# A change to a kernel

A Trainium2 kernel in Tile for eight cores. Each change is traced through the code before it is run; then its result is given, and at the end why.

## The reference

~~~python
import numpy as np
import jax
import jax.numpy as jnp
def _softmax(x, axis=-1):
    return jax.nn.softmax(x, axis=axis)
def _gelu(x):
    return jax.nn.gelu(x, approximate=True)
def _silu(x):
    return jax.nn.silu(x)
def _sigmoid(x):
    return jax.nn.sigmoid(x)
def _layernorm(x, axis=-1, eps=1e-05):
    m = jnp.mean(x, axis=axis, keepdims=True)
    v = jnp.var(x, axis=axis, keepdims=True)
    return (x - m) / jnp.sqrt(v + eps)
def _scatter_add(tgt, idx, src, axis=0):
    return tgt.at[idx].add(src)
def _segment_sum(src, seg, n):
    return jax.ops.segment_sum(src, seg, n)
kernel_name = 'mk_recurrent_d1_jaxref_r4_265dea'
def setup_float32(seed: int=0):
    np.random.seed(seed)
    _w = jnp.asarray
    def _L0_attn_setup():
        import jax, jax.numpy as jnp
        import numpy as np
        HEADS = 16
        def fenwick_mask(T):
            m = np.zeros((T, T), dtype=bool)
            for i in range(T):
                j = i + 1
                while j <= T:
                    m[i, j - 1] = True
                    j += j & -j
                step = 1
                while i - step >= 0:
                    m[i, i - step] = True
                    step *= 2
            m &= np.tril(np.ones((T, T), dtype=bool))
            return jnp.asarray(m)
        key = jax.random.key(0)
        ks = jax.random.split(key, 4)
        B, T, C = (2, 512, 256)
        x = jax.random.normal(ks[0], (B, T, C), dtype=jnp.float32)
        W_qkv = jax.random.normal(ks[1], (C, 3 * C), dtype=jnp.float32) * C ** (-0.5)
        b_qkv = jnp.zeros((3 * C,), dtype=jnp.float32)
        W_proj = jax.random.normal(ks[2], (C, C), dtype=jnp.float32) * C ** (-0.5)
        b_proj = jnp.zeros((C,), dtype=jnp.float32)
        return {'x': x, 'W_qkv': W_qkv, 'b_qkv': b_qkv, 'W_proj': W_proj, 'b_proj': b_proj}
    _L0_attn_in = _L0_attn_setup()
    def _L0_ffn_setup():
        import jax, jax.numpy as jnp
        import numpy as np
        DIM = 256
        HID = 256
        N_ROUTED = 7
        N_SHARED = 1
        TOP_K = 2
        B, S = (4, 512)
        key = jax.random.key(0)
        ks = jax.random.split(key, 8)
        sc = 0.02
        return {'x': jax.random.normal(ks[0], (B, S, DIM), jnp.float32), 'gate_w': jax.random.normal(ks[1], (N_ROUTED, DIM), jnp.float32) * sc, 'expert_bias': jnp.zeros((N_ROUTED,), jnp.float32), 'sw1': jax.random.normal(ks[2], (DIM, HID), jnp.float32) * sc, 'sb1': jnp.zeros((HID,), jnp.float32), 'sw2': jax.random.normal(ks[3], (HID, DIM), jnp.float32) * sc, 'sb2': jnp.zeros((DIM,), jnp.float32), 'rw1': jax.random.normal(ks[4], (N_ROUTED, DIM, HID), jnp.float32) * sc, 'rb1': jnp.zeros((N_ROUTED, HID), jnp.float32), 'rw2': jax.random.normal(ks[5], (N_ROUTED, HID, DIM), jnp.float32) * sc, 'rb2': jnp.zeros((N_ROUTED, DIM), jnp.float32)}
    _L0_ffn_in = _L0_ffn_setup()
    _d = {'L0_attn_x': _L0_attn_in['x'], 'L0_attn_W_qkv': _L0_attn_in['W_qkv'], 'L0_attn_b_qkv': _L0_attn_in['b_qkv'], 'L0_attn_W_proj': _L0_attn_in['W_proj'], 'L0_attn_b_proj': _L0_attn_in['b_proj'], 'L0_ffn_gate_w': _L0_ffn_in['gate_w'], 'L0_ffn_expert_bias': _L0_ffn_in['expert_bias'], 'L0_ffn_sw1': _L0_ffn_in['sw1'], 'L0_ffn_sb1': _L0_ffn_in['sb1'], 'L0_ffn_sw2': _L0_ffn_in['sw2'], 'L0_ffn_sb2': _L0_ffn_in['sb2'], 'L0_ffn_rw1': _L0_ffn_in['rw1'], 'L0_ffn_rb1': _L0_ffn_in['rb1'], 'L0_ffn_rw2': _L0_ffn_in['rw2'], 'L0_ffn_rb2': _L0_ffn_in['rb2']}
    _x0 = _d['L0_attn_x']
    _d['L0_attn_x'] = jax.random.normal(jax.random.fold_in(jax.random.key(0), 1), (8, 512, 256), dtype=_x0.dtype)
    del _x0
    return _d
def reference_float32(L0_attn_x, L0_attn_W_qkv, L0_attn_b_qkv, L0_attn_W_proj, L0_attn_b_proj, L0_ffn_gate_w, L0_ffn_expert_bias, L0_ffn_sw1, L0_ffn_sb1, L0_ffn_sw2, L0_ffn_sb2, L0_ffn_rw1, L0_ffn_rb1, L0_ffn_rw2, L0_ffn_rb2):
    def _L0_attn_ref(x, W_qkv, b_qkv, W_proj, b_proj):
        import jax, jax.numpy as jnp
        import numpy as np
        HEADS = 16
        def fenwick_mask(T):
            m = np.zeros((T, T), dtype=bool)
            for i in range(T):
                j = i + 1
                while j <= T:
                    m[i, j - 1] = True
                    j += j & -j
                step = 1
                while i - step >= 0:
                    m[i, i - step] = True
                    step *= 2
            m &= np.tril(np.ones((T, T), dtype=bool))
            return jnp.asarray(m)
        B, T, C = x.shape
        H = HEADS
        Dh = C // H
        scale = Dh ** (-0.5)
        qkv = (x @ W_qkv + b_qkv).reshape(B, T, 3, H, Dh)
        qkv = jnp.transpose(qkv, (2, 0, 3, 1, 4))
        q, k, v = (qkv[0], qkv[1], qkv[2])
        attn = jnp.einsum('bhtd,bhsd->bhts', q, k) * scale
        mask = fenwick_mask(T)
        attn = jnp.where(mask[None, None], attn, -jnp.inf)
        attn = jax.nn.softmax(attn, axis=-1)
        out = jnp.einsum('bhts,bhsd->bhtd', attn, v)
        out = jnp.transpose(out, (0, 2, 1, 3)).reshape(B, T, C)
        return out @ W_proj + b_proj
    def _L0_ffn_ref(x, gate_w, expert_bias, sw1, sb1, sw2, sb2, rw1, rb1, rw2, rb2):
        import jax, jax.numpy as jnp
        import numpy as np
        DIM = 256
        HID = 256
        N_ROUTED = 7
        N_SHARED = 1
        TOP_K = 2
        B, S = (4, 512)
        b, s, d = x.shape
        xf = x.reshape(-1, d)
        sh = jax.nn.gelu(xf @ sw1 + sb1, approximate=False) @ sw2 + sb2
        sh = sh / N_SHARED
        logits = xf @ gate_w.T + jax.lax.stop_gradient(expert_bias)
        topv, topi = jax.lax.top_k(logits, TOP_K)
        w = jax.nn.softmax(topv, axis=-1)
        combine = jnp.sum(jax.nn.one_hot(topi, N_ROUTED, dtype=xf.dtype) * w[..., None], axis=1)
        h = jax.nn.gelu(jnp.einsum('td,edh->eth', xf, rw1) + rb1[:, None, :], approximate=False)
        out_e = jnp.einsum('eth,ehd->etd', h, rw2) + rb2[:, None, :]
        routed = jnp.einsum('te,etd->td', combine, out_e)
        return (sh + routed).reshape(b, s, d)
    x = L0_attn_x
    xn = _layernorm(x, axis=-1)
    s = _L0_attn_ref(xn, L0_attn_W_qkv, L0_attn_b_qkv, L0_attn_W_proj, L0_attn_b_proj)
    g = _silu(_L0_ffn_ref(xn, L0_ffn_gate_w, L0_ffn_expert_bias, L0_ffn_sw1, L0_ffn_sb1, L0_ffn_sw2, L0_ffn_sb2, L0_ffn_rw1, L0_ffn_rb1, L0_ffn_rw2, L0_ffn_rb2))
    x = x + s * g
    return x
_drawn_inputs = setup_float32
def setup_float32(seed=0):
    import zlib
    import numpy as np
    out = dict(_drawn_inputs(seed))
    spreads = {'L0_attn_b_qkv': (0.0, 0.8),
     'L0_attn_b_proj': (0.0, 0.8),
     'L0_ffn_expert_bias': (0.0, 0.699),
     'L0_ffn_sb1': (0.0, 0.8),
     'L0_ffn_sb2': (0.0, 0.307),
     'L0_ffn_rb1': (0.0, 0.8),
     'L0_ffn_rb2': (0.0, 0.451)}
    factors = {'L0_ffn_gate_w': 3.374,
     'L0_ffn_sw1': 4.221,
     'L0_ffn_sw2': 3.936,
     'L0_ffn_rw1': 5.871,
     'L0_ffn_rw2': 5.484}
    for name, (base, spread) in spreads.items():
        noise = np.random.default_rng([zlib.crc32(name.encode()), seed]).standard_normal(out[name].shape)
        drawn = base * np.exp(spread * noise) if base else spread * noise
        out[name] = jnp.asarray(drawn.astype(out[name].dtype))
    for name, factor in factors.items():
        out[name] = (out[name] * factor).astype(out[name].dtype)
    return out
def setup_inputs():
    return {k: jnp.asarray(v).astype(jnp.bfloat16) for k, v in setup_float32(0).items()}
def reference(**inputs):
    out = reference_float32(**{k: v.astype(jnp.float32) for k, v in inputs.items()})
    return jax.tree.map(lambda v: v.astype(jnp.bfloat16), out)
~~~

## The kernel

This version passes the check below.

~~~python
import concourse.bass as bass
import concourse.tile as tile
from concourse import mybir
from concourse.libnrt import (
    PhysicalAddress,
    get_dma_mask_from_physical,
    logical_to_physical_core_id,
)
from concourse.masks import make_identity
F32 = mybir.dt.float32
BF16 = mybir.dt.bfloat16
AF = mybir.ActivationFunctionType
ALU = mybir.AluOpType
AX = mybir.AxisListType
PSUM = bass.MemoryType.PSUM
DRAM = bass.MemoryType.DRAM
DIAGS = [0, 1, 2, 4, 8, 16, 32, 64, 128, 256]
ND = 10
NEG = -1.0e30
POOL_PRODUCTS = [(0, 0), (1, 9), (1, 0), (1, 1)]
def input_shard_spec():
    return {"L0_attn_x": (("core_a", "core_b", "hbm"), None, None)}
def kernel(tc: tile.TileContext, ins: dict, outs: list) -> None:
    nc = tc.nc
    V, A, P, T, S = nc.vector, nc.scalar, nc.gpsimd, nc.tensor, nc.sync
    x_d = ins["L0_attn_x"]
    wqkv_d, bqkv_d = ins["L0_attn_W_qkv"], ins["L0_attn_b_qkv"]
    wp_d, bp_d = ins["L0_attn_W_proj"], ins["L0_attn_b_proj"]
    gate_d, eb_d = ins["L0_ffn_gate_w"], ins["L0_ffn_expert_bias"]
    sw1_d, sb1_d = ins["L0_ffn_sw1"], ins["L0_ffn_sb1"]
    sw2_d, sb2_d = ins["L0_ffn_sw2"], ins["L0_ffn_sb2"]
    rw1_d, rb1_d = ins["L0_ffn_rw1"], ins["L0_ffn_rb1"]
    rw2_d, rb2_d = ins["L0_ffn_rw2"], ins["L0_ffn_rb2"]
    out_d = outs[0]
    with (
        tc.tile_pool(name="const", bufs=1) as cp,
        tc.tile_pool(name="work", bufs=1) as wp,
        tc.tile_pool(name="rot", bufs=2) as rp,
        tc.tile_pool(name="dram", bufs=1, space=DRAM) as dp,
        tc.tile_pool(name="psg", bufs=3, space=PSUM) as pg,
        tc.tile_pool(name="psh", bufs=3, space=PSUM) as ph,
        tc.tile_pool(name="pso", bufs=2, space=PSUM) as po,
        tc.manual_schedule(
            engines={
                mybir.EngineType.Activation,
                mybir.EngineType.DVE,
                mybir.EngineType.Pool,
                mybir.EngineType.SP,
                mybir.EngineType.PE,
            }
        ),
    ):
        x = wp.tile([128, 4, 256], BF16, name="x")
        xv = x_d[0].rearrange("(b p) c -> p b c", p=128)
        grow = cp.tile([14, 128], BF16, name="grow")
        rows = cp.tile([20, 128], BF16, name="rows")
        wqkv = cp.tile([128, 2, 768], BF16, name="wqkv")
        wqkv_v = wqkv_d.rearrange("(k p) n -> p k n", p=128)
        w1 = cp.tile([128, 16, 256], BF16, name="w1")
        w2 = cp.tile([128, 16, 256], BF16, name="w2")
        wpr = cp.tile([128, 2, 256], BF16, name="wpr")
        bvb = cp.tile([128, 2], BF16, name="bvb")
        rw1v = rw1_d.rearrange("e (k p) h -> p (e k) h", p=128)
        rw2v = rw2_d.rearrange("e (k p) h -> p (e k) h", p=128)
        S.dma_start(out=x[:, 0:2], in_=xv[:, 0:2])
        S.dma_start(out=x[:, 2:4], in_=xv[:, 2:4])
        S.dma_start(out=grow[:], in_=gate_d.rearrange("e (k p) -> (e k) p", p=128))
        S.dma_start(out=wqkv[:, 0], in_=wqkv_v[:, 0])
        S.dma_start(out=wqkv[:, 1], in_=wqkv_v[:, 1])
        v_dr = dp.tile([544, 256], BF16, name="v_dr")
        warm = cp.tile([128, 512], BF16, name="warm")
        V.memset(warm[:], 0.0)
        S.dma_start(out=v_dr[0:32], in_=warm[0:32, 0:256])
        S.dma_start(out=rows[0:4], in_=bqkv_d[0:512].rearrange("(r p) -> r p", p=128))
        S.dma_start(out=w1[:, 14:16], in_=sw1_d.rearrange("(k p) h -> p k h", p=128))
        S.dma_start(out=w1[:, 0:6], in_=rw1v[:, 0:6])
        S.dma_start(out=w1[:, 6:14], in_=rw1v[:, 6:14])
        S.dma_start(out=w2[:, 14:16], in_=sw2_d.rearrange("(k p) h -> p k h", p=128))
        with nc.allow_non_contiguous_dma("256 bias elements"):
            for a in range(2):
                S.dma_start(
                    out=bvb[:, a : a + 1],
                    in_=bqkv_d[512:768].rearrange("(h a d o) -> a d h o", a=2, d=8, o=1)[a],
                )
        for a in range(2):
            S.dma_start(
                out=wpr[:, a], in_=wp_d.rearrange("(h a d) c -> a d h c", a=2, d=8)[a]
            )
        b2 = cp.tile([128, 256], BF16, name="b2")
        bp = cp.tile([128, 256], BF16, name="bp")
        S.dma_start(out=bp[:], in_=bp_d[:].partition_broadcast(128))
        S.dma_start(out=w2[:, 0:6], in_=rw2v[:, 0:6])
        ident = cp.tile([128, 128], BF16, name="ident")
        V.memset(ident[:], 0.0)
        P.affine_select(
            out=ident[:],
            in_=ident[:],
            pattern=[[-1, 128]],
            compare_op=ALU.not_equal,
            fill=1.0,
            base=0,
            channel_multiplier=1,
        )
        ident = ident[:]
        ebias = cp.tile([128, 7], BF16, name="ebias")
        P.dma_start(out=ebias[:], in_=eb_d[:].partition_broadcast(128))
        P.dma_start(out=rows[4:18], in_=rb1_d.rearrange("e (k p) -> (e k) p", p=128))
        P.dma_start(out=rows[18:20], in_=sb1_d[:].rearrange("(k p) -> k p", p=128))
        eps = cp.tile([128, 1], F32, name="eps")
        V.memset(eps[:], 1e-5)
        dummy = cp.tile([128, 1], F32, name="dummy")
        A.activation(out=dummy[:], in_=eps[:], func=AF.Sqrt)
        ones = cp.tile([128, 128], BF16, name="ones")
        V.memset(ones[:], 1.0)
        kT = wp.tile([128, 2, 768], BF16, name="kT")
        V.memset(kT[:, :, 0:256], 0.0)
        vs = wp.tile([128, 8, 4, 256], BF16, name="vs")
        V.memset(vs[0:64, 7, 0, :], 0.0)
        V.memset(b2[:], 0.0)
        L = wp.tile([128, 4, 8], F32, name="L")
        comb = wp.tile([128, 4, 8], BF16, name="comb")
        V.memset(L[:], NEG)
        combT = wp.tile([128, 512], BF16, name="combT")
        V.memset(combT[:], 0.0)
        V.memset(comb[:], 1.0)
        warm_ps = ph.tile([128, 512], F32, name="warm_ps", tag="h")
        for _ in range(5):
            T.matmul(warm_ps[:], lhsT=warm[:, 0:128], rhs=warm[:], start=True, stop=True)
        hsel = cp.tile([128, 8], BF16, name="hsel")
        P.memset(hsel[:], 1.0)
        P.affine_select(
            out=hsel[:], in_=hsel[:], pattern=[[-16, 8]], compare_op=ALU.is_ge,
            fill=0.0, base=0, channel_multiplier=1,
        )
        P.affine_select(
            out=hsel[:], in_=hsel[:], pattern=[[16, 8]], compare_op=ALU.is_ge,
            fill=0.0, base=15, channel_multiplier=-1,
        )
        maskn = cp.tile([128, 2, ND, 16], BF16, name="maskn")
        V.memset(maskn[:], 0.0)
        for i, d in enumerate(DIAGS):
            if d == 0:
                continue
            if d >= 128:
                P.memset(maskn[:, 0 : (2 if d == 256 else 1), i], NEG)
            else:
                P.affine_select(
                    out=maskn[:, 0, i],
                    in_=maskn[:, 0, i],
                    pattern=[[0, 16]],
                    compare_op=ALU.is_ge,
                    fill=NEG,
                    base=-d,
                    channel_multiplier=1,
                )
        stats = wp.tile([128, 4, 6], F32, name="stats")
        mv = wp.tile([128, 4, 2], F32, name="mv")
        rstd = wp.tile([128, 4], F32, name="rstd")
        xn = wp.tile([128, 4, 256], BF16, name="xn")
        xT = wp.tile([128, 2, 512], BF16, name="xT")
        xnT = wp.tile([128, 2, 512], BF16, name="xnT")
        cols = cp.tile([128, 20], F32, name="cols")
        gT = cp.tile([128, 7, 2], BF16, name="gT")
        bv = cp.tile([128, 2], F32, name="bv")
        xT_ps = po.tile([128, 2, 512], BF16, name="xT_ps", tag="f")
        for b in range(4):
            for k in range(2):
                T.transpose(
                    xT_ps[:, k, b * 128 : (b + 1) * 128], x[:, b, k * 128 : (k + 1) * 128], ident
                )
        g_ps = po.tile([128, 14], BF16, name="g_ps", tag="f")
        T.transpose(g_ps[:], grow[:], ident[0:14, 0:14])
        T.matmul(warm_ps[:], lhsT=warm[:, 0:128], rhs=warm[:], start=True, stop=True)
        rsd = [slice(0, 2), slice(2, 4)]
        def root(g):
            A.activation(out=rstd[:, rsd[g]], in_=mv[:, rsd[g], 1], func=AF.Sqrt, bias=eps[:])
        def normalize(b):
            V.tensor_scalar(
                out=xn[:, b],
                in0=x[:, b],
                scalar1=mv[:, b, 0:1],
                scalar2=rstd[:, b : b + 1],
                op0=ALU.subtract,
                op1=ALU.mult,
            )
        def invert(g):
            V.reciprocal(out=rstd[:, rsd[g]], in_=rstd[:, rsd[g]])
        xnT_g = []
        def transpose_xn(b):
            if b % 2 == 0:
                xnT_ps = pg.tile([128, 2, 256], BF16, name="xnT_ps", tag="g")
                xnT_g.append(xnT_ps)
            for k in range(2):
                T.transpose(
                    xnT_g[-1][:, k, b % 2 * 128 : (b % 2 + 1) * 128],
                    xn[:, b, k * 128 : (k + 1) * 128],
                    ident,
                )
        m16 = wp.tile([128, 1], F32, name="m16")
        junk = wp.tile([128, 256], BF16, name="junk")
        A.activation(out=junk[:], in_=x[:, 3], func=AF.Copy, scale=1.0 / 4096, accum_out=m16[:])
        V.bn_stats(out=stats[:, 0], in_=x[:, 0])
        V.bn_stats(out=stats[:, 1], in_=x[:, 1])
        V.bn_aggr(out=mv[:, 0], in_=stats[:, 0])
        V.bn_aggr(out=mv[:, 1], in_=stats[:, 1])
        root(0)
        A.activation(
            out=junk[:],
            in_=x[:, 3],
            func=AF.Square,
            bias=m16[:],
            scale=-1.0 / 16,
            accum_out=mv[:, 3, 1:2],
        )
        V.bn_stats(out=stats[:, 2], in_=x[:, 2])
        V.bn_aggr(out=mv[:, 2], in_=stats[:, 2])
        V.tensor_scalar(
            out=mv[:, 3, 0:1], in0=m16[:], scalar1=16.0, scalar2=None, op0=ALU.mult
        )
        invert(0)
        normalize(0)
        normalize(1)
        root(1)
        invert(1)
        normalize(2)
        A.copy(out=gT[:].rearrange("p e k -> p (e k)"), in_=g_ps[:])
        for k in range(2):
            A.copy(out=xT[:, k], in_=xT_ps[:, k])
        transpose_xn(0)
        transpose_xn(1)
        cs_ps = ph.tile([128, 7], F32, name="cs_ps", tag="h")
        for k in range(2):
            T.matmul(cs_ps[:], lhsT=ones[:], rhs=gT[:, :, k], start=k == 0, stop=k == 1)
        cols_ps = ph.tile([128, 20], BF16, name="cols_ps", tag="h")
        T.transpose(cols_ps[:], rows[:], ident[0:20, 0:20])
        transpose_xn(2)
        V.tensor_copy(out=xnT[:, :, 0:256], in_=xnT_g[0][:])
        normalize(3)
        cs = wp.tile([128, 7], F32, name="cs")
        A.copy(out=cs[:], in_=cs_ps[:])
        A.activation(out=dummy[:], in_=eps[:], func=AF.Gelu)
        lg = wp.tile([128, 4, 7], F32, name="lg")
        r1 = wp.tile([128, 4, 7], F32, name="r1")
        r2 = wp.tile([128, 4, 7], F32, name="r2")
        m8 = wp.tile([128, 4, 8], F32, name="m8")
        mr = wp.tile([128, 4], F32, name="mr")
        th = wp.tile([128, 4], F32, name="th")
        wt = wp.tile([128, 4], F32, name="wt")
        bc47 = lambda ap: ap.unsqueeze(2).to_broadcast([128, 4, 7])
        P.tensor_tensor(out=mr[:], in0=mv[:, :, 0], in1=rstd[:], op=ALU.mult)
        P.tensor_tensor(
            out=r2[:], in0=cs[:].unsqueeze(1).to_broadcast([128, 4, 7]), in1=bc47(mr[:]), op=ALU.mult
        )
        P.tensor_tensor(
            out=r2[:],
            in0=ebias[:].unsqueeze(1).to_broadcast([128, 4, 7]),
            in1=r2[:],
            op=ALU.subtract,
        )
        lg_ps = po.tile([128, 4, 7], F32, name="lg_ps", tag="f")
        for b in range(4):
            for k in range(2):
                T.matmul(
                    lg_ps[:, b],
                    lhsT=xT[:, k, b * 128 : (b + 1) * 128],
                    rhs=gT[:, :, k],
                    start=k == 0,
                    stop=k == 1,
                )
        V.tensor_copy(out=lg[:], in_=lg_ps[:])
        V.tensor_copy(out=cols[:], in_=cols_ps[:])
        P.tensor_tensor(out=r1[:], in0=lg[:], in1=bc47(rstd[:]), op=ALU.mult)
        P.tensor_tensor(out=L[:, :, 0:7], in0=r1[:], in1=r2[:], op=ALU.add)
        P.dma_start(out=b2[0:7], in_=rb2_d[:, :])
        P.dma_start(out=b2[7:8], in_=sb2_d[:].rearrange("(o c) -> o c", o=1))
        qT = wp.tile([128, 2, 512], BF16, name="qT")
        def project_v(h, between=None):
            ps = ph.tile([128, 2, 256], F32, name="v_ps", tag="h")
            for j in range(2):
                b = h * 2 + j
                if j and between:
                    between()
                for k in range(2):
                    T.matmul(
                        ps[:, j],
                        lhsT=xnT[:, k, b * 128 : (b + 1) * 128],
                        rhs=wqkv[:, k, 512:768],
                        start=k == 0,
                        stop=k == 1,
                    )
            return ps
        def keep_v(h, ps):
            A.copy(
                out=vs[:, 0, h * 2 : h * 2 + 2].rearrange("p j (d h) -> p j d h", h=16),
                in_=ps[:].rearrange("p j (h d) -> p j d h", d=16),
            )
        def project_qk(which, h, between=None):
            first = which == h == 0
            ps = (ph if first else pg).tile(
                [128, 2, 256], F32, name="qk_ps", tag="h" if first else "g"
            )
            for a in range(2):
                for k in range(2):
                    c0 = which * 256 + a * 128
                    T.matmul(
                        ps[:, a],
                        lhsT=wqkv[:, k, c0 : c0 + 128],
                        rhs=xnT[:, k, h * 256 : (h + 1) * 256],
                        start=k == 0,
                        stop=k == 1,
                    )
            for a in range(2):
                bcol = cols[:, which * 2 + a : 1 + which * 2 + a]
                if which == 0:
                    A.activation(
                        out=qT[:, a, h * 256 : (h + 1) * 256],
                        in_=ps[:, a],
                        func=AF.Identity,
                        bias=bcol,
                    )
                    if a == 0 and between:
                        between()
                else:
                    V.tensor_scalar(
                        out=kT[:, a, (h + 1) * 256 : (h + 2) * 256],
                        in0=ps[:, a],
                        scalar1=bcol,
                        scalar2=None,
                        op0=ALU.add,
                    )
        v0 = project_v(0, lambda: transpose_xn(3))
        V.tensor_copy(out=xnT[:, :, 256:512], in_=xnT_g[1][:])
        for b in range(4):
            V.max(out=m8[:, b], in_=L[:, b])
        V.tensor_tensor(out=th[:], in0=m8[:, :, 0], in1=m8[:, :, 1], op=ALU.subtract)
        V.tensor_tensor(out=r1[:], in0=L[:, :, 0:7], in1=bc47(m8[:, :, 0]), op=ALU.is_ge)
        V.tensor_tensor(out=r2[:], in0=L[:, :, 0:7], in1=bc47(m8[:, :, 1]), op=ALU.is_ge)
        def routing_weights():
            A.activation(out=th[:], in_=th[:], func=AF.Tanh, scale=0.5)
            P.tensor_scalar(
                out=wt[:], in0=th[:], scalar1=-0.5, scalar2=0.5, op0=ALU.mult, op1=ALU.add
            )
            P.tensor_tensor(out=r1[:], in0=r1[:], in1=bc47(th[:]), op=ALU.mult)
            P.tensor_tensor(out=r2[:], in0=r2[:], in1=bc47(wt[:]), op=ALU.mult)
            P.tensor_tensor(out=comb[:, :, 0:7], in0=r1[:], in1=r2[:], op=ALU.add)
        project_qk(0, 0, routing_weights)
        project_qk(1, 0)
        P.tensor_copy(out=bv[:], in_=bvb[:])
        keep_v(0, v0)
        project_qk(0, 1)
        project_qk(1, 1)
        keep_v(1, project_v(1))
        def shift_v(i):
            d = DIAGS[i]
            if d <= 32:
                S.dma_start(
                    out=vs[:, i],
                    in_=v_dr[32 - d : 544 - d].rearrange("(b p) c -> p b c", p=128),
                )
            else:
                S.dma_start(out=vs[d:128, i], in_=vs[0 : 128 - d, 0])
                S.dma_start(out=vs[0:d, i, 1:4], in_=vs[128 - d : 128, 0, 0:3])
        sc = []
        for g in range(2):
            sc_g = pg.tile([128, 2, ND, 16], F32, name="sc", tag="g")
            sc.append(sc_g)
        T.matmul(
            sc[0][:].rearrange("p b d h -> p (b d h)"),
            lhsT=ident,
            rhs=maskn[:].rearrange("p b d h -> p (b d h)"),
            start=True,
            stop=False,
            skip_group_check=True,
        )
        prods = {}
        def product(g, i):
            d = DIAGS[i]
            lo = max(g * 256, d // 128 * 128)
            hi = (g + 1) * 256
            on_pool = (g, i) in POOL_PRODUCTS
            pr = rp.tile([128, 2, 256], BF16, name="pr", tag="prp" if on_pool else "pr", bufs=8)
            (P if on_pool else V).tensor_tensor(
                out=pr[:, :, 0 : hi - lo],
                in0=qT[:, :, lo:hi],
                in1=kT[:, :, 256 + lo - d : 256 + hi - d],
                op=ALU.mult,
            )
            prods[g, i] = pr, lo, hi
        def score(g, i):
            if (g, i) not in prods:
                product(g, i)
            pr, lo, hi = prods[g, i]
            for b in range(lo // 128, hi // 128):
                for a in range(2):
                    T.matmul(
                        sc[g][:, b - g * 2, i, a * 8 : (a + 1) * 8],
                        lhsT=pr[:, a, b * 128 - lo : (b + 1) * 128 - lo],
                        rhs=hsel[:],
                        start=g > 0,
                        stop=True,
                        skip_group_check=True,
                    )
        hT = wp.tile([128, 8, 2, 512], BF16, name="hT")
        bc = wp.tile([128, 7, 512], BF16, name="bc")
        def first_layer(e, j, act=True, keep=False):
            ps = (pg if keep else ph).tile(
                [128, 512], F32, name="h_ps", tag="g" if keep else "h"
            )
            for k in range(2):
                T.matmul(
                    ps[:],
                    lhsT=w1[:, 2 * e + k, j * 128 : (j + 1) * 128],
                    rhs=xnT[:, k],
                    start=k == 0,
                    stop=k == 1,
                )
            if act:
                activate(e, j, ps)
            return ps
        def activate(e, j, ps):
            bcol = 18 if e == 7 else 4 + 2 * e
            A.activation(
                out=hT[:, e, j], in_=ps[:], func=AF.Gelu, bias=cols[:, bcol + j : bcol + j + 1]
            )
        def gate(e, engine):
            engine.tensor_tensor(
                out=hT[:, e],
                in0=hT[:, e],
                in1=bc[:, e].unsqueeze(1).to_broadcast([128, 2, 512]),
                op=ALU.mult,
            )
        sxs = []
        def before_exp(g):
            mx = rp.tile([128, 2, 16], F32, name="mx", tag="mx")
            V.tensor_reduce(
                out=mx[:], in_=sc[g][:].rearrange("p b d h -> p b h d"), axis=AX.X, op=ALU.max
            )
            sx = rp.tile([128, 2, ND, 16], F32, name="sx", tag="sx")
            V.tensor_tensor(
                out=sx[:],
                in0=sc[g][:],
                in1=mx[:].unsqueeze(2).to_broadcast([128, 2, ND, 16]),
                op=ALU.subtract,
            )
            sxs.append(sx)
        for i in POOL_PRODUCTS:
            product(*i)
        cT_ps = po.tile([8, 512], BF16, name="cT_ps", tag="f")
        comb_dr = dp.tile([7, 512], BF16, name="comb_dr")
        for h in range(2):
            S.dma_start(
                out=v_dr[32 + h * 256 : 288 + h * 256].rearrange("(b p) c -> p b c", p=128),
                in_=vs[:, 0, h * 2 : h * 2 + 2],
            )
        for b in range(4):
            T.transpose(cT_ps[:, b * 128 : (b + 1) * 128], comb[:, b], ident)
        A.copy(out=combT[0:8], in_=cT_ps[:])
        S.dma_start(out=comb_dr[:], in_=combT[0:7])
        shift_v(7)
        def load_bc(lo, hi):
            S.dma_start(
                out=bc[:, lo:hi].rearrange("p e t -> p (e t)"),
                in_=comb_dr[lo:hi].rearrange("e t -> (e t)").partition_broadcast(128),
            )
        first_layer(7, 0)
        first_layer(7, 1)
        load_bc(0, 2)
        shift_v(1)
        shift_v(2)
        shift_v(3)
        load_bc(2, 4)
        shift_v(4)
        shift_v(5)
        shift_v(6)
        load_bc(4, 7)
        S.dma_start(out=w2[:, 6:14], in_=rw2v[:, 6:14])
        first_layer(0, 0)
        for g in range(2):
            for i in (1, 2, 3, 4, 5, 6, 7, 8):
                if (g, i) not in POOL_PRODUCTS:
                    product(g, i)
        for i in (1, 2, 3, 0):
            score(0, i)
        first_layer(0, 1)
        for i in (4, 5, 6):
            score(0, i)
        first_layer(1, 0)
        score(0, 7)
        score(0, 8)
        before_exp(0)
        score(1, 9)
        first_layer(1, 1)
        for i in (2, 3, 4, 0):
            score(1, i)
        for i in (5, 6, 1, 7, 8):
            score(1, i)
        before_exp(1)
        late0 = first_layer(2, 0, False)
        late = first_layer(2, 1, False)
        gate(0, P)
        gate(1, P)
        wn = wp.tile([128, 4, ND, 16], BF16, name="wn")
        exs = []
        for g in range(2):
            ex = rp.tile([128, 2, ND, 16], BF16, name="ex", tag="ex")
            A.activation(out=ex[:], in_=sxs[g][:], func=AF.Exp, scale=0.25)
            exs.append(ex)
        activate(2, 0, late0)
        activate(2, 1, late)
        gate(2, P)
        def after_exp():
            sm = [rp.tile([128, 2, 16], F32, name="sm", tag="sm") for _ in exs]
            for g in range(2):
                V.tensor_reduce(
                    out=sm[g][:],
                    in_=exs[g][:].rearrange("p b d h -> p b h d"),
                    axis=AX.X,
                    op=ALU.add,
                )
            rs = [rp.tile([128, 2, 16], BF16, name="rs", tag="rs") for _ in exs]
            for g in range(2):
                with nc.allow_low_precision("factors of bf16 weights"):
                    V.reciprocal(out=rs[g][:], in_=sm[g][:])
            for g in range(2):
                V.tensor_tensor(
                    out=wn[:, g * 2 : g * 2 + 2],
                    in0=exs[g][:],
                    in1=rs[g][:].unsqueeze(2).to_broadcast([128, 2, ND, 16]),
                    op=ALU.mult,
                )
        av_all = []
        avT = wp.tile([128, 2, 512], BF16, name="avT")
        tsls = [slice(b * 128, (b + 1) * 128) for b in range(4)]
        def far_values(b):
            fp = rp.tile([128, 2, 256], BF16, name="fp", tag="fp")
            for n, back in enumerate((1, 2)):
                P.tensor_tensor(
                    out=fp[:, n].rearrange("p (d h) -> p d h", h=16),
                    in0=vs[:, 0, b - back].rearrange("p (d h) -> p d h", h=16),
                    in1=wn[:, b, 8 + n].unsqueeze(1).to_broadcast([128, 16, 16]),
                    op=ALU.mult,
                )
            terms[b].extend([fp[:, 0], fp[:, 1]])
        def near_values(b, i0):
            i1 = i0 + 4
            if i0 == 0:
                prods[b] = rp.tile([128, ND, 256], BF16, name="prod", tag="prod", bufs=4)
            prod = prods[b]
            v4 = lambda ap: ap.rearrange("p i (d h) -> p i d h", h=16)
            V.tensor_tensor(
                out=v4(prod[:, i0:i1]),
                in0=v4(vs[:, i0:i1, b]),
                in1=wn[:, b, i0:i1].unsqueeze(2).to_broadcast([128, 4, 16, 16]),
                op=ALU.mult,
            )
        terms = {b: [] for b in range(4)}
        def add_values(b):
            prod = prods[b]
            V.tensor_tensor(out=prod[:, 0:4], in0=prod[:, 0:4], in1=prod[:, 4:8], op=ALU.add)
            terms[b] = [prod[:, i] for i in range(4)] + terms[b]
        def add_pairs(b):
            prod = prods[b]
            V.tensor_tensor(out=prod[:, 0:2], in0=prod[:, 0:2], in1=prod[:, 2:4], op=ALU.add)
            del terms[b][2:4]
        def far_products(b):
            prod = prods[b]
            for i, back in ((8, 1), (9, 2)):
                if b >= back:
                    terms[b].append(prod[:, i])
                    V.tensor_tensor(
                        out=prod[:, i].rearrange("p (d h) -> p d h", h=16),
                        in0=vs[:, 0, b - back].rearrange("p (d h) -> p d h", h=16),
                        in1=wn[:, b, i].unsqueeze(1).to_broadcast([128, 16, 16]),
                        op=ALU.mult,
                    )
        def sum_values(b):
            ps = (ph if b else pg).tile(
                [128, 2, 128], F32, name="av_ps", tag="h" if b else "g"
            )
            for a in range(2):
                for n, term in enumerate(terms[b]):
                    T.matmul(
                        ps[:, a],
                        lhsT=term[:, a * 128 : (a + 1) * 128],
                        rhs=ident,
                        start=n == 0,
                        stop=n == len(terms[b]) - 1,
                    )
            av_all.append(ps)
        def keep_sums(b):
            for a in range(2):
                A.activation(
                    out=avT[:, a, tsls[b]], in_=av_all[b][:, a], func=AF.Identity, bias=bv[:, a : a + 1]
                )
        s_banks = []
        def seed(n):
            A.copy(
                out=s_banks[n][:].rearrange("p (j c) -> p j c", j=2),
                in_=bp[:].unsqueeze(1).to_broadcast([128, 2, 256]),
            )
        def s_part(b):
            return s_banks[b % 2][:, b // 2 * 256 : (b // 2 + 1) * 256]
        def project_out(b):
            for a in range(2):
                T.matmul(
                    s_part(b),
                    lhsT=avT[:, a, tsls[b]],
                    rhs=wpr[:, a],
                    start=False,
                    stop=a == 1,
                    skip_group_check=True,
                )
        o = wp.tile([128, 4, 256], BF16, name="o")
        every = wp.tile([128, 4, 8, 256], BF16, name="every")
        f_all = []
        def open_second(h):
            f_ps = po.tile([128, 2, 256], F32, name="f_ps", tag="f")
            f_all.append(f_ps)
            for j in range(2):
                T.matmul(
                    f_ps[:, j],
                    lhsT=combT[:, tsls[h + 2 * j]],
                    rhs=b2[:],
                    start=j == 0,
                    stop=False,
                    skip_group_check=True,
                )
        def second_layer(experts, blocks):
            for e in experts:
                for b in blocks:
                    for j in range(2):
                        T.matmul(
                            f_all[b % 2][:, b // 2],
                            lhsT=hT[:, e, j, tsls[b]],
                            rhs=w2[:, 2 * e + j],
                            start=False,
                            stop=e == 4 and j == 1,
                            skip_group_check=True,
                        )
        def finish_block(b, between=None, parts=1):
            gl = rp.tile([128, 256], F32, name="gl", tag="gl")
            sg = rp.tile([128, 256], BF16, name="sg", tag="sg")
            n = 256 // parts
            cols_of = [slice(i * n, (i + 1) * n) for i in range(parts)]
            for c in cols_of:
                A.activation(out=gl[:, c], in_=f_all[b % 2][:, b // 2, c], func=AF.Silu)
            for c in cols_of:
                V.tensor_tensor(out=sg[:, c], in0=s_part(b)[:, c], in1=gl[:, c], op=ALU.mult)
            if between:
                between()
            for c in cols_of:
                V.tensor_tensor(out=o[:, b, c], in0=sg[:, c], in1=x[:, b, c], op=ALU.add)
        every_block = range(4)
        open_second(0)
        open_second(1)
        second_layer((7,), every_block)
        for j in range(2):
            s_banks.append(first_layer(3, j, keep=True))
        second_layer((0,), every_block)
        first_layer(4, 0)
        after_exp()
        for b in range(4):
            near_values(b, 0)
        near_values(0, 4)
        near_values(1, 4)
        add_values(0)
        far_products(1)
        add_pairs(0)
        add_values(1)
        gate(3, P)
        second_layer((1,), (0,))
        first_layer(4, 1)
        gate(4, P)
        second_layer((1,), (1,))
        seed(0)
        first_layer(5, 0)
        second_layer((1,), (2,))
        first_layer(5, 1)
        second_layer((1,), (3,))
        first_layer(6, 0)
        first_layer(6, 1)
        sum_values(0)
        keep_sums(0)
        A.activation(out=dummy[:], in_=eps[:], func=AF.Silu)
        second_layer((2,), every_block)
        far_values(2)
        far_values(3)
        gate(5, V)
        add_pairs(1)
        gate(6, V)
        sum_values(1)
        keep_sums(1)
        second_layer((3, 5, 6, 4), (0,))
        project_out(0)
        near_values(2, 4)
        near_values(3, 4)
        add_values(2)
        finish_block(0, lambda: add_pairs(2))
        add_values(3)
        seed(1)
        second_layer((3, 5, 6, 4), (1,))
        project_out(1)
        sum_values(2)
        finish_block(1, lambda: add_pairs(3))
        keep_sums(2)
        second_layer((3, 5, 6, 4), (2,))
        project_out(2)
        finish_block(2)
        second_layer((3,), (3,))
        sum_values(3)
        keep_sums(3)
        second_layer((5, 6, 4), (3,))
        project_out(3)
        finish_block(3, parts=2)
        out_v = out_d.rearrange("r (b p) c -> b p r c", p=128)
        with tc.collective(
            replica_groups=[list(range(8))], shared_outs=[every[:]], sems=4
        ) as cc:
            for arm in tc.SwitchCoreId([mybir.EngineType.Pool, mybir.EngineType.SP], n=128):
                rank = arm.logical % 8
                lead = logical_to_physical_core_id(
                    arm.logical - rank, arm.node_id_4, trn_type="TRN2"
                )
                pa = PhysicalAddress.from_phys(lead)
                if rank == 0:
                    cc.wait_entry_barrier(synchronizes=[every[:]])
                for b in range(4):
                    if rank:
                        cc.remote_dma(
                            every[:, b, rank],
                            o[:, b],
                            remote_sem=cc.sems[b],
                            pid=pa.pnc,
                            routing_id=pa.rid,
                            dma_engine_mask=get_dma_mask_from_physical(arm.pa.phys, lead),
                        )
                    else:
                        total = 0
                        for r in range(1, 8):
                            src = logical_to_physical_core_id(
                                arm.logical + r, arm.node_id_4, trn_type="TRN2"
                            )
                            total += get_dma_mask_from_physical(src, lead).bit_count()
                        S.dma_start(out=out_v[b, :, 0], in_=o[:, b])
                        cc.wait_inc(cc.sems[b], total, acquire=[every[:, b]])
                        S.dma_start(out=out_v[b, :, 1:8], in_=every[:, b, 1:8])
~~~

## The check

Each version is built for the chip and then run in the instruction-level simulator with its race detector on. The run must end, and the outputs must be finite and agree with the reference within bounds. A version can fail by a data race, a semaphore race, a deadlock, NaN or inf, wrong values, a read of memory that it has not written, or a refusal by the build. The simulator fills memory that was never written with NaN and refuses most reads of bytes that still belong to an earlier tile. Tile gives a tile its slot at its first write; tiles of one tag take their slots in the order in which the code first writes them, while other ready work may be reordered; a deadlock over slots is found when the kernel is built.

## Change 1, to the kernel above

~~~diff
--- before.py
+++ after.py
@@ -89,6 +89,9 @@
         b2 = cp.tile([128, 256], BF16, name="b2")
         bp = cp.tile([128, 256], BF16, name="bp")
         S.dma_start(out=bp[:], in_=bp_d[:].partition_broadcast(128))
+        for b in range(4):
+            S.dma_start(out=b2[b:28:4], in_=rb2_d[:, :])
+        S.dma_start(out=b2[28:32], in_=sb2_d[:].partition_broadcast(4))
         S.dma_start(out=w2[:, 0:6], in_=rw2v[:, 0:6])
         ident = cp.tile([128, 128], BF16, name="ident")
         V.memset(ident[:], 0.0)
@@ -118,10 +121,19 @@
         V.memset(vs[0:64, 7, 0, :], 0.0)
         V.memset(b2[:], 0.0)
         L = wp.tile([128, 4, 8], F32, name="L")
-        comb = wp.tile([128, 4, 8], BF16, name="comb")
+        comb = wp.tile([128, 8, 4], BF16, name="comb")
         V.memset(L[:], NEG)
-        combT = wp.tile([128, 512], BF16, name="combT")
-        V.memset(combT[:], 0.0)
+        combT = wp.tile([32, 128], BF16, name="combT")
+        combB = wp.tile([128, 4, 128], BF16, name="combB")
+        V.memset(combB[:], 0.0)
+        bsel = cp.tile([32, 4], BF16, name="bsel")
+        with nc.allow_low_precision("zeros and ones"):
+            V.tensor_reduce(
+                out=bsel[:],
+                in_=ident[0:32, 0:32].rearrange("p (e b) -> p b e", b=4),
+                axis=AX.X,
+                op=ALU.add,
+            )
         V.memset(comb[:], 1.0)
         warm_ps = ph.tile([128, 512], F32, name="warm_ps", tag="h")
         for _ in range(5):
@@ -271,8 +283,6 @@
         V.tensor_copy(out=cols[:], in_=cols_ps[:])
         P.tensor_tensor(out=r1[:], in0=lg[:], in1=bc47(rstd[:]), op=ALU.mult)
         P.tensor_tensor(out=L[:, :, 0:7], in0=r1[:], in1=r2[:], op=ALU.add)
-        P.dma_start(out=b2[0:7], in_=rb2_d[:, :])
-        P.dma_start(out=b2[7:8], in_=sb2_d[:].rearrange("(o c) -> o c", o=1))
         qT = wp.tile([128, 2, 512], BF16, name="qT")
         def project_v(h, between=None):
             ps = ph.tile([128, 2, 256], F32, name="v_ps", tag="h")
@@ -342,7 +352,7 @@
             )
             P.tensor_tensor(out=r1[:], in0=r1[:], in1=bc47(th[:]), op=ALU.mult)
             P.tensor_tensor(out=r2[:], in0=r2[:], in1=bc47(wt[:]), op=ALU.mult)
-            P.tensor_tensor(out=comb[:, :, 0:7], in0=r1[:], in1=r2[:], op=ALU.add)
+            P.tensor_tensor(out=comb[:, 0:7].rearrange("p e b -> p b e"), in0=r1[:], in1=r2[:], op=ALU.add)
         project_qk(0, 0, routing_weights)
         project_qk(1, 0)
         P.tensor_copy(out=bv[:], in_=bvb[:])
@@ -445,17 +455,16 @@
             sxs.append(sx)
         for i in POOL_PRODUCTS:
             product(*i)
-        cT_ps = po.tile([8, 512], BF16, name="cT_ps", tag="f")
+        cT_ps = po.tile([32, 128], BF16, name="cT_ps", tag="f")
         comb_dr = dp.tile([7, 512], BF16, name="comb_dr")
         for h in range(2):
             S.dma_start(
                 out=v_dr[32 + h * 256 : 288 + h * 256].rearrange("(b p) c -> p b c", p=128),
                 in_=vs[:, 0, h * 2 : h * 2 + 2],
             )
-        for b in range(4):
-            T.transpose(cT_ps[:, b * 128 : (b + 1) * 128], comb[:, b], ident)
-        A.copy(out=combT[0:8], in_=cT_ps[:])
-        S.dma_start(out=comb_dr[:], in_=combT[0:7])
+        T.transpose(cT_ps[:], comb[:].rearrange("p e b -> p (e b)"), ident)
+        A.copy(out=combT[:], in_=cT_ps[:])
+        S.dma_start(out=comb_dr[:].rearrange("e (b t) -> (e b) t", b=4), in_=combT[0:28])
         shift_v(7)
         def load_bc(lo, hi):
             S.dma_start(
@@ -497,6 +506,12 @@
         before_exp(1)
         late0 = first_layer(2, 0, False)
         late = first_layer(2, 1, False)
+        P.tensor_tensor(
+            out=combB[0:32],
+            in0=combT[:].unsqueeze(1).to_broadcast([32, 4, 128]),
+            in1=bsel[:].unsqueeze(2).to_broadcast([32, 4, 128]),
+            op=ALU.mult,
+        )
         gate(0, P)
         gate(1, P)
         wn = wp.tile([128, 4, ND, 16], BF16, name="wn")
@@ -613,18 +628,18 @@
         o = wp.tile([128, 4, 256], BF16, name="o")
         every = wp.tile([128, 4, 8, 256], BF16, name="every")
         f_all = []
-        def open_second(h):
+        for h in range(2):
             f_ps = po.tile([128, 2, 256], F32, name="f_ps", tag="f")
             f_all.append(f_ps)
-            for j in range(2):
-                T.matmul(
-                    f_ps[:, j],
-                    lhsT=combT[:, tsls[h + 2 * j]],
-                    rhs=b2[:],
-                    start=j == 0,
-                    stop=False,
-                    skip_group_check=True,
-                )
+        def second_bias(b):
+            T.matmul(
+                f_all[b % 2][:, b // 2],
+                lhsT=combB[:, b],
+                rhs=b2[:],
+                start=False,
+                stop=False,
+                skip_group_check=True,
+            )
         def second_layer(experts, blocks):
             for e in experts:
                 for b in blocks:
@@ -633,7 +648,7 @@
                             f_all[b % 2][:, b // 2],
                             lhsT=hT[:, e, j, tsls[b]],
                             rhs=w2[:, 2 * e + j],
-                            start=False,
+                            start=e == 7 and j == 0 and b < 2,
                             stop=e == 4 and j == 1,
                             skip_group_check=True,
                         )
@@ -651,11 +666,11 @@
             for c in cols_of:
                 V.tensor_tensor(out=o[:, b, c], in0=sg[:, c], in1=x[:, b, c], op=ALU.add)
         every_block = range(4)
-        open_second(0)
-        open_second(1)
         second_layer((7,), every_block)
         for j in range(2):
             s_banks.append(first_layer(3, j, keep=True))
+        for b in every_block:
+            second_bias(b)
         second_layer((0,), every_block)
         first_layer(4, 0)
         after_exp()
~~~

### Trace

1. Hunks in order, without judgement.
- Hunk 1: after the `bp` load, four SP DMAs write `b2[b:28:4]` from `rb2_d`, and one writes `b2[28:32]` from `sb2_d`.
- Hunk 2: `comb` becomes [128, 8, 4] and `combT` becomes [32, 128]. New `combB` [128, 4, 128] is zeroed, and new `bsel` [32, 4] is reduced from `ident`. The lines `V.memset(b2[:], 0.0)` and `V.memset(comb[:], 1.0)` stay as context.
- Hunk 3: removes the two Pool DMAs that loaded `b2[0:7]` and `b2[7:8]`.
- Hunk 4: the Pool add writes `comb[:, 0:7]` through a rearranged view.
- Hunk 5: `cT_ps` becomes [32, 128], tag "f". One transpose replaces four, and the copy and the `comb_dr` store change shape.
- Hunk 6: a Pool product builds `combB[0:32]`.
- Hunks 7 to 9: `open_second` goes. The f_ps tiles are made in a loop, `second_bias` accumulates with `start=False`, and expert 7 opens the banks for b < 2.

2. Is each new `b2` write the right shape? For b = 0 the rows are 0, 4, ..., 24, which is seven; for b = 3 they are 3, 7, ..., 27, also seven. Each matches `rb2_d[:, :]`, [7, 256]. Rows 28 to 31 take four copies of `sb2`. The strided step is in dim 0, the partition dim. The Trainium skill says the DGE takes the partition from dim 0, and nothing in these patterns steps partitions in a later dim. Row e*4+b is meant to hold rb2[e].

3. Who else writes `b2`, and when? In the new text the order of writers is:
- `S.dma_start(out=b2[b:28:4], in_=rb2_d[:, :])` four times and `S.dma_start(out=b2[28:32], ...)`, placed between the `bp` and `w2[:, 0:6]` loads;
- then, after `ident`, `ebias`, `eps`, `ones`, `kT` and `vs`, the retained `V.memset(b2[:], 0.0)`.

Before the change the memset came first and the Pool DMAs came much later, after the logits. Those late DMAs are removed in hunk 3, and no other line writes `b2`.

4. Could the memset run ahead of the DMAs because it is on another queue? The write-after-write dependency is tracked from traced order, so the five DMAs are the earlier accesses and the memset the later one. The memset, on VectorE, waits for the DMA completions and then writes all 128 partitions × 256 columns. That is ordered, hence no race, but the surviving content of `b2` is zero in every row, rows 0 to 31 included.

5. Does that wait close a cycle? The DMAs queued on SP ahead of the `b2` ones need at most `warm`, whose `V.memset(warm[:], 0.0)` precedes on VectorE. The other loads read inputs only. VectorE therefore stalls for some time and continues; there is no cycle.

6. Who reads `b2`? Only `second_bias`, `rhs=b2[:]`. With `b2` all zero, each of the four matmuls adds 0 to `f_all[b % 2][:, b // 2]`. Neither the routed output biases nor the shared one enters the sum in any other place; the `cols` tile carries only the first-layer and qk biases.

7. Size of the effect. `rb2` has spread 0.451 and `sb2` 0.307. Two routing weights that sum to 1 pick the former, so the missing term per element is about 0.45 to 0.5 in spread. It goes through Silu, is multiplied by `s` (whose `b_proj` alone has spread 0.8) and is added to `x` of spread 1. Errors of a few tenths over much of the output are far above bf16 rounding.

8. Is `bsel` legal and right? `ident[0:32, 0:32].rearrange("p (e b) -> p b e", b=4)` is [32, 4, 8], and the reduction on X gives [32, 4] with a 1 where p % 4 == b. The rearrangement stays in the free dim, the bf16 output sits inside `allow_low_precision`, and `ident` is finished by the Pool `affine_select` traced earlier.

9. Is `comb` complete? The `[128, 4, 7]` view receives the weights, and e = 7 keeps 1.0. The flattening "p (e b)" gives 32 columns, and the transpose gives [32, 128], an even unit-step bf16 run. `combT[0:28]` stored as "(e b) t" puts comb[e] at block b into `comb_dr[e, b*128 + t]`, as `load_bc` expects.

10. Is `combB` sound? Partitions 32 to 127 are zeroed by `V.memset(combB[:], 0.0)`, and partitions 0 to 31 are overwritten by the Pool product of `combT` and `bsel`. All are SBUF operands, so the rule that GpSimd has no PSUM access is respected. For b = 2 only rows p % 4 == 2 survive, matching the intended `b2` rows.

11. Do the PSUM flags hold after `open_second` goes? `second_layer((7,), every_block)` runs b = 0 (start at j = 0, then add), b = 1 likewise in the other bank, then b = 2 with `start=False` into columns 256 to 511 of bank 0. The Trainium skill states that `first_mm` clears bits over the whole 2 KiB bank and that a later matmul overwrites where the bit is clear. So b = 2 and 3 overwrite at j = 0 and add at j = 1. `second_bias` and the later experts accumulate; nothing re-clears these banks.

12. Slots of tag "f": xT_ps, g_ps, lg_ps, cT_ps, f_ps, f_ps over two slots. First writes keep the same order, and cT_ps is drained by `A.copy(out=combT[:], ...)` long before. On Pool, `combB` comes before `gate(0, P)`; its inputs come from ScalarE and VectorE earlier, so PE waiting at `second_bias` meets no circular wait.

13. Weighing: the routing, selection and PSUM opening hold. The certain fault on every schedule is that the retained memset erases the moved bias loads. The forecast is a run that ends with finite outputs lacking `rb2` and `sb2`, and fails on values.

Verdict before the run: it gives wrong values (chance of passing: 3 in 100).

### Result

The version gave wrong values.

~~~text
AssertionError: relative error 1.809209e-01 > 2e-2
assert 0.18092092169781884 < 0.02
~~~

## Trying a fix

Steps 3 and 4 found the fault behind the relative error of 1.809209e-01 against 2e-2: the retained `V.memset(b2[:], 0.0)` erases the five moved loads. The zeroing must precede them, so that rows 0 to 31 keep the biases and rows 32 to 127 stay finite.

~~~diff
--- before.py
+++ after.py
@@ -88,4 +88,5 @@
             )
         b2 = cp.tile([128, 256], BF16, name="b2")
+        V.memset(b2[:], 0.0)
         bp = cp.tile([128, 256], BF16, name="bp")
         S.dma_start(out=bp[:], in_=bp_d[:].partition_broadcast(128))
@@ -120,5 +121,4 @@
         vs = wp.tile([128, 8, 4, 256], BF16, name="vs")
         V.memset(vs[0:64, 7, 0, :], 0.0)
-        V.memset(b2[:], 0.0)
         L = wp.tile([128, 4, 8], F32, name="L")
         comb = wp.tile([128, 8, 4], BF16, name="comb")
~~~

With the memset traced first, the five loads wait for it and land last, so `second_bias` multiplies `combB` by real biases. The memset depends on nothing, so the SP wait cannot close a cycle, and no tile is added. The remaining risk is a wrong row order or selection that the zeros hid, but row 4e+b agrees in `b2`, `comb` and `bsel`, and rows 28 to 31 meet the weight 1.0. Chance of passing: 94 in 100.

The patched version passed the check.

The run confirms that the order of the memset and the five loads was the whole fault seen by the check; the patched version was not run on a chip. The patch cures the fault and keeps every part of the change. The SP loads of `b2`, and those queued behind them, now come after the VectorE memset of `b2`. The row order and `bsel` passed with nonzero biases, though no run tested them alone.

## Why change 1 failed

The rule that decides the case is Tile's: accesses to the same bytes of a tile, of which at least one is a write, are ordered as the code traces them, so the last writer traced before a reader decides what it gets. It comes from the write order in the code and from Tile's dependency tracking; the message gives only the size of the error. Before the change the memset came first and the two Pool DMAs followed it. A chip would be harmed too, since the same ordered program zeroes the biases (not run).

The trace in hindsight. The forecast was right. Step 3 decided it by listing the writers of `b2` in order, and step 4 added that the memset waits for the DMAs, so no race comes first. Steps 3, 4 and 6 hold. The estimate in step 7, errors of a few tenths over much of the output, agrees in order of size with the reported error. The patched version keeps `bsel`, `combB`, the single transpose and expert 7's `start`, and it passed with real biases in `b2`, which supports steps 8 to 12 for the simulator only. Step 5's claim of no cycle is borne out by a run that ended with values.

To carry over. When a load is moved earlier in a Tile kernel, list every writer of its destination in code order, and check that no memset or other write of the loaded bytes now stands between the load and its reader unless it is meant to replace them.
